# A change to a kernel

A Trainium2 kernel in Tile for eight cores. Each change is traced through the code before it is run; then its result is given, and at the end why.

## The inputs

From the reference program:

~~~python
kernel_name = 'mk_decoder_preln_d1_seqx_r2_ff607e'
~~~

The reference program's inputs, by name, type and shape, before any split over the cores:

~~~text
x: bfloat16 [16, 256, 512]
ctx_1024: bfloat16 [16, 256, 512]
L0_attn_W_in: bfloat16 [2048, 512]
L0_attn_conv_w: bfloat16 [1024, 4]
L0_attn_conv_b: bfloat16 [1024]
L0_attn_W_xproj: bfloat16 [33, 1024]
L0_attn_A_log: bfloat16 [16]
L0_attn_D_param: bfloat16 [1024]
L0_attn_W_out: bfloat16 [512, 1024]
L0_xattn_Wq: bfloat16 [512, 512]
L0_xattn_bq: bfloat16 [512]
L0_xattn_Wk: bfloat16 [512, 512]
L0_xattn_bk: bfloat16 [512]
L0_xattn_Wv: bfloat16 [512, 512]
L0_xattn_bv: bfloat16 [512]
L0_xattn_Wo: bfloat16 [512, 512]
L0_xattn_bo: bfloat16 [512]
L0_ffn_Wr: bfloat16 [512, 8]
L0_ffn_br: bfloat16 [8]
L0_ffn_W1: bfloat16 [8, 512, 2048]
L0_ffn_b1: bfloat16 [8, 2048]
L0_ffn_W2: bfloat16 [8, 2048, 512]
L0_ffn_b2: bfloat16 [8, 512]
~~~

## The kernel

This version passes the check below. Parts that the changes do not touch are left out, as marked.

~~~python
import concourse.bass as bass
import concourse.tile as tile
from concourse import mybir
from concourse.libnrt import PhysicalAddress, get_dma_mask_from_physical, logical_to_physical_core_id
from concourse.masks import make_identity
ALL = ("core_a", "core_b", "hbm")
F32 = mybir.dt.float32
BF = mybir.dt.bfloat16
I32 = mybir.dt.int32
U32 = mybir.dt.uint32
OP = mybir.AluOpType
AF = mybir.ActivationFunctionType
X = mybir.AxisListType.X
# ... lines 14 to 25 left out
def kernel(tc, ins, outs):
    nc = tc.nc
    V, S, G, T = nc.vector, nc.scalar, nc.gpsimd, nc.tensor
    out = outs[0]
    cnt = [0]
    def evac(o, i):
        cnt[0] += 1
        if cnt[0] % 2:
# ... lines 34 to 39 stand in the diff
        sh[axis] = n
        return a.broadcast_to(sh)
    main = tc.sbuf_pool(name="main", bufs=1)
    dram = tc.tile_pool(name="dram", bufs=1, space=bass.MemoryType.DRAM)
    with main as mp, dram as dp:
        midp = tc.sbuf_pool(name="mid", bufs=1)
        mid = midp.__enter__()
        ident = mp.tile([128, 128], BF, name="ident")
        make_identity(nc, ident[:])
        ones = mp.tile([1, 512], BF, name="ones")
        G.memset(ones[:], 1.0)
        ones128 = mp.tile([128, 128], BF, name="ones128")
        G.memset(ones128[:], 1.0)
        zer = mid.tile([128, 2048], BF, name="zer")
# ... lines 54 to 60 stand in the diff
        G.memset(bmask[:], 1.0)
        G.affine_select(out=bmask[:], in_=bmask[:], pattern=[[-16, 8], [0, 32]], compare_op=OP.is_ge, fill=0.0,
                        base=0, channel_multiplier=1)
        G.affine_select(out=bmask[:], in_=bmask[:], pattern=[[16, 8], [0, 32]], compare_op=OP.is_ge, fill=0.0,
                        base=15, channel_multiplier=-1)
        sel = mid.tile([128, 8, 32], F32, name="sel")
        G.memset(sel[:], 0.0)
        G.tensor_copy(out=sel[:, :, 15:16], in_=bmask[:, :, 0:1])
        cmask = mid.tile([128, 2, 256], F32, name="cmask")
        G.memset(cmask[:], 1.0)
        G.affine_select(out=cmask[:], in_=cmask[:], pattern=[[-128, 2], [1, 256]], compare_op=OP.is_ge, fill=0.0,
                        base=0, channel_multiplier=-1)
        iota8 = mp.tile([128, 8], F32, name="iota8")
        G.iota(iota8[:], pattern=[[1, 8]], base=0, channel_multiplier=0, allow_small_or_imprecise_dtypes=True)
        iotab = mp.tile([128, 128], BF, name="iotab")
        G.iota(iotab[:], pattern=[[1, 128]], base=1, channel_multiplier=0, allow_small_or_imprecise_dtypes=True)
        iota16 = mid.tile([128, 16], F32, name="iota16")
        G.iota(iota16[:], pattern=[[1, 16]], base=1, channel_multiplier=0, allow_small_or_imprecise_dtypes=True)
        steps = mp.tile([128, 4, 16], F32, name="steps")
        for it in range(4):
            G.tensor_scalar(out=steps[:, it, :], in0=iota16[:], scalar1=16.0 ** -(it + 1), scalar2=None, op0=OP.mult)
        thr6 = mp.tile([128, 6], F32, name="thr6")
        G.iota(thr6[:], pattern=[[128, 6]], base=1, channel_multiplier=0, allow_small_or_imprecise_dtypes=True)
        G.memset(thr6[:, 5:6], float(CAP + 1))
        vals = mp.tile([128, 32, 4], F32, name="vals")
# ... lines 86 to 95 stand in the diff
        bqk = mid.tile([128, 2, 4], BF, name="bqk")
        bvo = mid.tile([1, 2, 512], BF, name="bvo")
        Wr = mp.tile([128, 4, 8], BF, name="Wr")
        br = mp.tile([1, 8], BF, name="br")
        WA = mid.tile([128, 8, 1536], BF, name="WA")
# ... lines 101 to 104 left out
        def wt_all(w, k):
            h, o = (k // 4, 1024 + (k % 4) * 128) if w == "out" else (k // 2, OFF[w] + (k % 2) * 128)
            return WA[:].rearrange("p (m h) f -> p m h f", h=2)[:, :, h, o:o + 128]
        def m4(ps):
            return ps.rearrange("p (m q) -> p m q", m=4)
        x1 = mid.tile([128, 4, 512], F32, name="x1")
# ... lines 111 to 115 left out
        bad = mp.tile([128, 4], F32, name="bad")
        recs = mid.tile([128, 8, 8], F32, name="recs")
        mhalf = mp.tile([128, 2], F32, name="mhalf")
        G.memset(mhalf[:], -0.5)
        G.memset(vaug[:, :, :, 32:33], 1.0)
# ... lines 121 to 133 stand in the diff
            for i, j in enumerate(js):
                V.tensor_scalar(out=dst[:, j, :], in0=src[:, j, :], scalar1=mv[:, i, 0:1], scalar2=rs[:, i:i + 1], op0=OP.subtract, op1=OP.mult)
        def act_T(dstT, src, ps, tiles=range(4), eng=None):
            for j in tiles:
                tp = ps.tile([128, 4, 128], BF, name="tp")
                for k in range(4):
                    T.transpose(out=tp[:, k, :], in_=src[:, j, k * 128:(k + 1) * 128], identity=ident[:])
                dst = dstT[:, :, j * 128:(j + 1) * 128]
                if eng is S:
                    S.copy(out=dst, in_=tp[:])
                elif eng is V:
                    V.tensor_copy(out=dst, in_=tp[:])
                else:
                    evac(dst, tp[:])
        with tc.sbuf_pool(name="pa", bufs=1) as pa, tc.psum_pool(name="psT", bufs=3) as psT, tc.psum_pool(name="psM", bufs=5) as psM:
            def load(o, i):
                nc.sync.dma_start(out=o, in_=i)
            ctr = pa.tile([128, 4, 512], BF, name="ctr")
            cw = pa.tile([128, 8, 4], BF, name="cw")
            cbb = pa.tile([128, 8], BF, name="cbb")
            Db = pa.tile([128, 8], BF, name="Db")
            alb = pa.tile([128, 1], BF, name="alb")
            Wxr = pa.tile([33, 1024], BF, name="Wxr")
            wnr = pa.tile([128, 2, 512], BF, name="wnr")
            war = pa.tile([128, 4, 256], BF, name="war")
            wor = pa.tile([128, 512], BF, name="wor")
            with nc.allow_non_contiguous_dma(reason="small"):
                load(wnr[:], ins["L0_attn_W_in"][:, :].rearrange("(u p) d -> p u d", p=128))
                load(xs[:], ins["x"][:, :, :].rearrange("b t d -> (b t) d").rearrange("(j p) d -> p j d", p=128))
                for i, w in enumerate("kvqo"):
                    load(war[:, i, :], ins["L0_xattn_W" + w][:, :])
                load(wor[:], ins["L0_attn_W_out"][:, :])
                load(ctr[:], ins["ctx_1024"][:, :, :].rearrange("b t d -> (b t) d").rearrange("(i p) d -> p i d", p=128))
                load(cw[:], ins["L0_attn_conv_w"][:, :].rearrange("(c p) k -> p c k", p=128))
                load(bqk[:, 1, :], ins["L0_xattn_bk"][:].rearrange("(c p) -> p c", p=128))
                load(cbb[:], ins["L0_attn_conv_b"][:].rearrange("(c p) -> p c", p=128))
                load(Wxr[:], ins["L0_attn_W_xproj"][:, :])
                for i in range(8):
                    load(alb[16 * i:16 * i + 16, :], ins["L0_attn_A_log"][:].rearrange("(s o) -> s o", o=1))
                load(Db[:], ins["L0_attn_D_param"][:].rearrange("(c p) -> p c", p=128))
                load(bvo[:, 0, :], ins["L0_xattn_bv"][:].rearrange("(o d) -> o d", o=1))
                load(bqk[:, 0, :], ins["L0_xattn_bq"][:].rearrange("(c p) -> p c", p=128))
                load(bvo[:, 1, :], ins["L0_xattn_bo"][:].rearrange("(o d) -> o d", o=1))
                load(Wr[:], ins["L0_ffn_Wr"][:, :].rearrange("(k p) e -> p k e", p=128))
                load(br[:], ins["L0_ffn_br"][:].rearrange("(o d) -> o d", o=1))
                load(b1[:], ins["L0_ffn_b1"][0].rearrange("(c p) -> p c", p=128))
                load(b2[:], ins["L0_ffn_b2"][:, :])
            WinT = pa.tile([128, 8, 4, 256], BF, name="WinT")
            wnm = pa.tile([128, 1024], BF, name="wnm")
            wam = pa.tile([128, 1536], BF, name="wam")
            with tc.high_priority():
                tp = psT.tile([128, 8, 128], BF, name="tp")
# ... lines 186 to 192 stand in the diff
                        T.transpose(out=tp[:, 2 * i + k, :], in_=war[:, i, k * 128:(k + 1) * 128], identity=ident[:])
                V.tensor_copy(out=wam[:, 0:1024], in_=tp[:].rearrange("p a q -> p (a q)"))
                tp = psT.tile([128, 8, 128], BF, name="tp")
                for k in range(4):
                    T.transpose(out=tp[:, k, :], in_=wor[:, k * 128:(k + 1) * 128], identity=ident[:])
                V.tensor_copy(out=wam[:, 1024:1536], in_=tp[:, 0:4, :].rearrange("p a q -> p (a q)"))
            with tc.collective(replica_groups=GROUPS, shared_outs=[WinT[:], WA[:]], sems=2) as cl:
                n1 = cl.remote_dma_broadcast_einops(WinT[:].rearrange("p r k o -> p r (k o)"), wnm[:], remote_sem=cl.sems[0], repeat="R p f -> S p R f")
                n2 = cl.remote_dma_broadcast_einops(WA[:], wam[:], remote_sem=cl.sems[1], repeat="R p f -> S p R f")
                cl.wait_inc(cl.sems[0], n1, acquire=[WinT[:]])
# ... lines 203 to 219 stand in the diff
                        continue
                    if c < 4:
                        S.mul(diag[:, c, k, :], ident[:], cwf[:, c, k:k + 1])
                    else:
                        G.tensor_scalar(out=diag[:, c, k, :], in0=ident[:], scalar1=cwf[:, c, k:k + 1], scalar2=None, op0=OP.mult)
            G.memset(zer[:], 0.0)
# ... lines 226 to 232 stand in the diff
            S.activation(out=Ac[:], in_=alb[:], func=AF.Exp)
            V.tensor_scalar(out=Ac[:], in0=Ac[:], scalar1=-1.0, scalar2=None, op0=OP.mult)
            V.tensor_scalar(out=bad[:, 2:3], in0=Ac[:], scalar1=-25.0, scalar2=None, op0=OP.is_ge)
            xp = pa.tile([128, 8, 2, 260], BF, name="xp")
            V.memset(xp[:, :, :, 0:4], 0.0)
            sz = mid.tile([128, 8, 512], BF, name="sz")
            xc = pa.tile([128, 8, 512], BF, name="xc")
            xd = mid.tile([128, 8, 512], BF, name="xd")
            xct = mid.tile([128, 4, 1024], BF, name="xct")
            mxc = mid.tile([128, 10], F32, name="mxc")
            mxj = mid.tile([128, 512], BF, name="Lm")
            cacc = [pa.tile([128, 512], F32, name=f"cacc{i}") for i in range(2)]
            def conv(c):
                if c in DVE_CONV:
                    ps2 = cacc[c // 2 % 2]
                    av = ps2[:].rearrange("p (b t) -> p b t", b=2)
                    V.tensor_scalar(out=av, in0=xp[:, c, :, 1:257], scalar1=cwf[:, c, 0:1], scalar2=None, op0=OP.mult)
                    for k in range(1, 4):
                        V.scalar_tensor_tensor(out=av, in0=xp[:, c, :, 1 + k:257 + k], scalar=cwf[:, c, k:k + 1], in1=av, op0=OP.mult, op1=OP.add)
                else:
                    ps2 = psM.tile([128, 512], F32, name="mm")
                    for k in range(4):
                        T.matmul(ps2[:].rearrange("p (b t) -> p b t", b=2), lhsT=diag[:, c, k, :], rhs=xp[:, c, :, 1 + k:257 + k],
                                 start=k == 0, stop=k == 3)
# ... lines 257 to 268 stand in the diff
                S.activation(out=sz[:, c, :], in_=ps[:], func=AF.Silu)
                conv(c)
            tpx = psT.tile([128, 8, 64], BF, name="tp")
            for c in range(8):
# ... lines 273 to 287 stand in the diff
            dt = pa.tile([128, 512], F32, name="dt")
            la = mid.tile([128, 512], F32, name="la")
            Bb = mid.tile([128, 512], F32, name="Bb")
            an = pa.tile([128, 2], F32, name="an")
            tmp = pa.tile([128, 512], F32, name="tmp")
            cum = pa.tile([128, 512], F32, name="cum")
            eL = pa.tile([128, 512], F32, name="eL")
# ... lines 295 to 301 stand in the diff
                S.activation(out=dt[:], in_=dt[:], func=AF.Exp)
# ... lines 303 to 328 stand in the diff
                    T.matmul(m4(ps[:]), lhsT=ctT[:, k, m * 128:(m + 1) * 128], rhs=wt_all("v", k), start=k == 0, stop=False)
                T.matmul(ps[:], lhsT=ones[:, 0:128], rhs=bvo[:, 0, :], start=False, stop=True)
                S.copy(out=vaug[:, m, :, 0:32], in_=ps[:].rearrange("p (h d) -> p h d", d=32))
        with tc.sbuf_pool(name="late", bufs=1, side="right") as lp:
            W1 = lp.tile([128, 4, 2048], BF, name="W1")
# ... lines 334 to 338 left out
            G.memset(xg[:], 0.0)
# ... lines 340 to 344 left out
            nc.sync.dma_start(out=W1[:], in_=ins["L0_ffn_W1"][0].rearrange("(k p) h -> p k h", p=128))
            nc.sync.dma_start(out=W2[:], in_=ins["L0_ffn_W2"][0].rearrange("(k p) h -> p k h", p=128))
            with tc.sbuf_pool(name="pb", bufs=1) as pb, tc.sbuf_pool(name="pe", bufs=4) as pe, \
                    tc.psum_pool(name="psS", bufs=2) as psS, tc.psum_pool(name="psO", bufs=1) as psO, \
                    tc.psum_pool(name="psM2", bufs=2) as psM, tc.psum_pool(name="psT2", bufs=1) as psT:
                cc = pb.tile([128, 4, 512], BF, name="cc")
                ccT = pb.tile([128, 4, 512], BF, name="ccT")
# ... lines 352 to 355 left out
                V.tensor_scalar(out=bqf[:], in0=bqk[:, 0, :], scalar1=isq, scalar2=None, op0=OP.mult)
                def scan_y(b):
                    bs = halves[b]
                    for kt in range(2):
                        ps = psM.tile([128, 512], F32, name="mm")
                        T.matmul(ps[:, 0:256], lhsT=Rm[:, b * 256 + kt * 128:b * 256 + kt * 128 + 128], rhs=Lm[:, bs], start=True, stop=True)
                        V.tensor_tensor(out=MT[:, b, kt, :], in0=ps[:, 0:256], in1=cmask[:, kt, :], op=OP.mult)
                    for c2 in range(4):
                        ps = psM.tile([128, 512], F32, name="mm")
                        for q in range(2):
                            c = 2 * c2 + q
                            T.matmul(ps[:, q * 256:q * 256 + 256], lhsT=xct[:, 2 * b, c * 128:(c + 1) * 128], rhs=MT[:, b, 0, :], start=True, stop=False)
                            T.matmul(ps[:, q * 256 + 128:q * 256 + 256], lhsT=xct[:, 2 * b + 1, c * 128:(c + 1) * 128], rhs=MT[:, b, 1, 128:256], start=False, stop=True)
# ... lines 369 to 389 stand in the diff
                    V.tensor_scalar(out=bad[:, 1:2], in0=bad[:, 1:2], scalar1=mxc[:, 9:10], scalar2=98.0, op0=OP.mult, op1=OP.is_le)
                def k_proj(m):
                    ps = psM.tile([128, 512], F32, name="mm")
                    for k in range(4):
                        T.matmul(ps[:], lhsT=wt("k", k, m), rhs=ctT[:, k, :], start=k == 0, stop=k == 3)
                    S.activation(out=kT[:, m, :], in_=ps[:], func=AF.Identity, bias=bkf[:, m:m + 1])
                def q_proj(b):
                    act_T(x1nT, x1n, psT, tiles=(2 * b, 2 * b + 1), eng=S)
                    for m2 in range(2):
                        ps = psM.tile([128, 512], F32, name="mm")
                        for q in range(2):
                            m = 2 * m2 + q
                            for k in range(4):
                                T.matmul(ps[:, q * 256:q * 256 + 256], lhsT=wt("q", k, m), rhs=x1nT[:, k, halves[b]], start=k == 0, stop=k == 3)
                            V.tensor_scalar(out=qT[:, m, halves[b]], in0=ps[:, q * 256:q * 256 + 256], scalar1=isq, scalar2=bqf[:, m:m + 1], op0=OP.mult, op1=OP.add)
                def wo(j):
                    act_T(ccT, cc, psT, tiles=(j,), eng=V)
                    ps = psM.tile([128, 512], F32, name="mm")
                    for m in range(4):
                        T.matmul(m4(ps[:]), lhsT=ccT[:, m, j * 128:(j + 1) * 128], rhs=wt_all("o", m), start=m == 0, stop=False)
                    T.matmul(ps[:], lhsT=ones[:, 0:128], rhs=bvo[:, 1, :], start=False, stop=True)
# ... lines 411 to 437 stand in the diff
                    V.tensor_copy(out=lg[:, j, :], in_=ps[:, 0:8])
                    V.max(out=mx[:, j, :], in_=lg[:, j, :])
                    V.max_index(out=mi[:, j, :], in_max=mx[:, j, :], in_values=lg[:, j, :])
                def attention(b, fill):
                    def scores(n):
                        hg, rp = n // 2, n % 2
                        sc = psS.tile([128, 2, 512], F32, name="sc")
                        for kt in range(2):
                            for ri in range(2):
                                r = rp * 2 + ri
                                T.matmul(sc[:, ri, kt * 256:kt * 256 + 256],
                                         lhsT=kT[32 * r:32 * r + 32, hg, b * 256 + kt * 128:b * 256 + kt * 128 + 128],
                                         rhs=qT[32 * r:32 * r + 32, hg, halves[b]], start=True, stop=True)
                        ex = pe.tile([128, 2, 512], BF, name="ex")
                        S.activation(out=ex[:], in_=sc[:], func=AF.Exp)
                        return ex
                    ex = scores(0)
                    po = None
                    for n in range(8):
                        nxt = scores(n + 1) if n < 7 else None
                        for f in fill.get(n, ()):
                            f()
                        hg, rp = n // 2, n % 2
                        if rp == 0:
                            po = psO.tile([128, 2, 4, 33], F32, name="po")
                        for ri in range(2):
                            for qt in range(2):
                                for kt in range(2):
                                    T.matmul(po[:, qt, rp * 2 + ri, :], lhsT=ex[:, ri, kt * 256 + qt * 128:kt * 256 + qt * 128 + 128],
                                             rhs=vaug[:, 2 * b + kt, n * 2 + ri, :], start=kt == 0, stop=kt == 1)
                        ex = nxt
                        if rp == 1:
                            rec = recs[:, 4 * b + hg, :].rearrange("p (q h) -> p q h", q=2)
                            V.reciprocal(out=rec, in_=po[:, :, :, 32])
# ... lines 472 to 479 stand in the diff
                    xch = fb.tile([128, 2, 8, 128], BF, name="xch")
                    pr = fb.tile([128, 3, 2, 16, 16], F32, name="pr")
                    for t in range(256):
                        if t % 128 == 0:
                            for b in range(2):
                                for c0 in (0, 4):
                                    tp = psT.tile([128, 4, 128], BF, name="tp")
                                    for c in range(4):
                                        T.transpose(out=tp[:, c, :], in_=xct[:, 2 * b + t // 128, (c0 + c) * 128:(c0 + c + 1) * 128], identity=ident[:])
                                    V.tensor_copy(out=xch[:, b, c0:c0 + 4, :], in_=tp[:])
                        if t % 16 == 0:
                            with nc.allow_non_contiguous_dma(reason="16 tokens of a state"):
                                for w in range(3):
                                    for b in range(2):
                                        nc.sync.dma_start(out=pr[:, w, b], in_=bc(pdr[w, :, b * 256 + t:b * 256 + t + 16], 0, 128))
                            S.activation(out=pr[:, 0], in_=pr[:, 0], func=AF.Exp)
                        a_, b_, c_ = (bc(pr[:, w, :, :, t % 16], 2, 8) for w in range(3))
                        V.tensor_tensor(out=H[:], in0=H[:], in1=a_, op=OP.mult)
                        V.tensor_tensor(out=h2[:], in0=bc(xch[:, :, :, t % 128], 3, 16), in1=b_, op=OP.mult)
                        V.tensor_tensor(out=H[:], in0=H[:], in1=h2[:], op=OP.add)
                        V.tensor_scalar(out=H[:], in0=H[:], scalar1=-100.0, scalar2=100.0, op0=OP.max, op1=OP.min)
                        V.tensor_tensor(out=h2[:], in0=H[:], in1=c_, op=OP.mult)
                        with nc.allow_low_precision(reason="y feeds a bf16 matmul"):
                            V.tensor_reduce(out=y2[:, :, :].rearrange("p c (b t) -> p b c t", b=2)[:, :, :, t], in_=h2[:], axis=X, op=OP.add)
                    for c in range(8):
                        V.tensor_tensor(out=y2[:, c, :], in0=y2[:, c, :], in1=sz[:, c, :], op=OP.mult)
                        V.tensor_tensor(out=y2[:, c, :], in0=y2[:, c, :], in1=xd[:, c, :], op=OP.add)
                def attention_exact(b, fb):
                    for n in range(16):
                        hg, r = n // 4, n % 4
                        for qt in range(2):
                            q0 = b * 256 + qt * 128
                            sc = psS.tile([128, 2, 512], F32, name="sc")
                            T.matmul(sc[:, 0, 0:256], lhsT=qT[32 * r:32 * r + 32, hg, q0:q0 + 128], rhs=kT[32 * r:32 * r + 32, hg, halves[b]], start=True, stop=True)
                            nm = fb.tile([128, 1], F32, name="nm")
                            V.tensor_reduce(out=nm[:], in_=sc[:, 0, 0:256], axis=X, op=OP.max)
                            V.tensor_scalar(out=nm[:], in0=nm[:], scalar1=-1.0, scalar2=None, op0=OP.mult)
                            P = fb.tile([128, 256], BF, name="P")
                            S.activation(out=P[:], in_=sc[:, 0, 0:256], func=AF.Exp, bias=nm[:, 0:1])
                            tp = psT.tile([128, 4, 128], BF, name="tp")
                            for kt in range(2):
                                T.transpose(out=tp[:, kt, :], in_=P[:, kt * 128:kt * 128 + 128], identity=ident[:])
                            PT = fb.tile([128, 2, 128], BF, name="PT")
                            V.tensor_copy(out=PT[:], in_=tp[:, 0:2, :])
                            po = psO.tile([128, 2, 4, 33], F32, name="po")
                            for kt in range(2):
                                T.matmul(po[:, 0, 0, :], lhsT=PT[:, kt, :], rhs=vaug[:, 2 * b + kt, n, :], start=kt == 0, stop=kt == 1)
                            V.reciprocal(out=nm[:], in_=po[:, 0, 0, 32:33])
                            V.tensor_scalar(out=cc[:, 2 * b + qt, n * 32:n * 32 + 32], in0=po[:, 0, 0, 0:32], scalar1=nm[:, 0:1], scalar2=None, op0=OP.mult)
                scan_y(0)
                out_proj(0)
                out_proj(1)
                k_proj(0)
                scan_y(1)
                k_proj(1)
                k_proj(2)
# ... lines 536 to 542 stand in the diff
                with tc.high_priority():
                    rf = recs[:].rearrange("p a c -> p (a c)")
                    V.tensor_scalar(out=rcl[:], in0=rf, scalar1=1e-30, scalar2=1e15, op0=OP.max, op1=OP.min)
                    V.tensor_tensor(out=rcl[:], in0=rcl[:], in1=rf, op=OP.is_equal)
                    V.tensor_reduce(out=bad[:, 0:1], in_=rcl[:], axis=X, op=OP.min)
                    V.tensor_tensor(out=bad[:, 1:2], in0=bad[:, 1:2], in1=bad[:, 2:3], op=OP.mult)
                    V.tensor_tensor(out=okb[:], in0=bad[:, 0:1], in1=bad[:, 1:2], op=OP.mult)
                    psf = psO.tile([128, 2, 4, 33], F32, name="po")
                    T.matmul(psf[:, 0, 0, 0:1], lhsT=ones128[:], rhs=okb[:], start=True, stop=True)
                    V.tensor_copy(out=flag[:], in_=psf[:, 0, 0, 0:1])
                wo_tail((2, 3))
                route(2)
                route(3)
                good = nc.values_load(flag[0:1, 0:1], min_val=0, max_val=128)
                with tc.If(good < 128, preferred_fallthrough_block=False):
                    with tc.sbuf_pool(name="fb", bufs=1) as fb:
# ... lines 559 to 564 left out
                        for j in range(4):
                            wo(j)
                            route(j)
            lm = lp.tile([128, 4, 8], F32, name="lm")
            V.tensor_tensor(out=lm[:], in0=mx[:], in1=mx[:, :, 0:1].broadcast_to([128, 4, 8]), op=OP.subtract)
            S.activation(out=lm[:], in_=lm[:], func=AF.Exp)
            sm = lp.tile([128, 4], F32, name="sm")
            V.tensor_reduce(out=sm[:], in_=lm[:], axis=X, op=OP.add)
            V.reciprocal(out=sm[:], in_=sm[:])
            g2 = lp.tile([128, 4, 2], F32, name="g2")
            V.tensor_tensor(out=g2[:], in0=lm[:, :, 0:2], in1=bc(sm[:], 2, 2), op=OP.mult)
# ... lines 576 to 578 left out
            for k in range(2):
                V.tensor_tensor(out=ge2[:, k], in0=bc(iota8[:], 2, 4), in1=bc(mif[:, :, k], 1, 8), op=OP.is_equal)
                V.tensor_tensor(out=ge2[:, k], in0=ge2[:, k], in1=bc(g2[:, :, k], 1, 8), op=OP.mult)
            V.tensor_tensor(out=gx[:], in0=ge2[:, 0], in1=ge2[:, 1], op=OP.add)
            midp.__exit__(None, None, None)
            with tc.sbuf_pool(name="pc", bufs=1) as pc:
                with tc.collective(replica_groups=GROUPS, shared_outs=[gm[:], xall[:]], sems=2) as cl:
                    sg, sx = cl.sems
                    n1 = cl.remote_dma_broadcast_einops(gm[:], gx[:], remote_sem=sg, rearrange="R P S F -> S P R F")
                    n2 = cl.remote_dma_broadcast_einops(xall[:, :].rearrange("(q j) d -> q (j d)", j=4), x3[:].rearrange("p j d -> p (j d)"),
                                                        remote_sem=sx, repeat="R p c -> S (R p) c")
# ... lines 590 to 592 left out
                with psC as psC:
# ... lines 594 to 596 left out
                    for it in range(4):
                        step = 16.0 ** -(it + 1)
                        cmp = pc.tile([128, 16, 32], BF, name=f"cmp{it}")
                        V.scalar_tensor_tensor(out=cmp[:], in0=bc(g, 1, 16), scalar=lo[:, 0:1], in1=bc(steps[:, it, :], 2, 32), op0=OP.subtract, op1=OP.is_ge)
                        ct = pc.tile([128, 16], BF, name=f"ct{it}")
                        with nc.allow_low_precision(reason="counts up to 32"):
                            V.tensor_reduce(out=ct[:], in_=cmp[:], axis=X, op=OP.add)
# ... lines 604 to 607 left out
                        V.tensor_scalar(out=cf_[:], in0=pk[:], scalar1=CAP - 0.5, scalar2=0.0, op0=OP.is_ge, op1=OP.add, accum_out=mt[:])
                        lo2 = pc.tile([128, 1], F32, name=f"lo{it}")
                        V.scalar_tensor_tensor(out=lo2[:], in0=mt[:], scalar=step, in1=lo[:], op0=OP.mult, op1=OP.add)
                        lo = lo2
                    hi = pc.tile([128, 1], F32, name="hi")
                    V.tensor_scalar(out=hi[:], in0=lo[:], scalar1=16.0 ** -4, scalar2=None, op0=OP.add)
# ... lines 614 to 616 left out
                    V.scalar_tensor_tensor(out=cls[:, 1, :], in0=g, scalar=lo[:, 0:1], in1=cls[:, 0, :], op0=OP.is_ge, op1=OP.subtract)
# ... lines 618 to 660 left out
                with tc.psum_pool(name="psT5", bufs=2) as psT, tc.psum_pool(name="psM5", bufs=4) as psM, tc.sbuf_pool(name="pd", bufs=1) as pd:
# ... lines 662 to 666 left out
                    for a in range(5):
                        tp = psT.tile([128, 4, 128], BF, name="tp")
# ... lines 669 to 676 left out
                            ps = psM.tile([128, 512], F32, name="mm")
# ... lines 678 to 686 left out
                    def w2_tile(h, a, earlier, after=None):
                        cs = slice(256 * h, 256 * h + 256)
                        n = min(128, CAP - a * 128)
                        ps = psM.tile([128, 256], F32, name="mm")
# ... lines 691 to 694 left out
                        if after is not None:
                            tc.add_manual_dep(ev.ins, after.ins.name, mybir.DependencyInfo(mybir.DependencyClass.NoSync, mybir.DependencyReason.SCHED_ONLY))
# ... lines 697 to 706 left out
                    def to_rank0(cl, q):
                        h, j0, j1 = parts[q]
                        cs = slice(256 * h, 256 * h + 256)
                        for arm in tc.SwitchCoreId([mybir.EngineType.Pool, mybir.EngineType.SP, mybir.EngineType.Activation], n=128):
                            rank = arm.logical % 8
                            if rank:
                                src = arm.pa.phys
                                dst = PhysicalAddress.from_phys(logical_to_physical_core_id(arm.logical - rank, 0, trn_type="TRN2"))
                                mask = get_dma_mask_from_physical(src, dst.phys)
                                cl.remote_dma(fa[q][:, rank - 1, :], fin[q][:].rearrange("p j d -> p (j d)"), remote_sem=cl.sems[2 + q], pid=dst.pnc,
                                              routing_id=dst.rid, dma_engine_mask=mask, local_sem=cl.sems[5])
# ... lines 718 to 750 left out
                        ps = psM.tile([128, 2, 256], F32, name="mm")
# ... lines 752 to 761 left out
~~~

## The check

Each version is built for the chip and then run in the instruction-level simulator with its race detector on. The run must end, and the outputs must be finite and agree with the reference within bounds. A version can fail by a data race, a semaphore race, a deadlock, NaN or inf, wrong values, a read of memory that it has not written, or a refusal by the build. The simulator fills memory that was never written with NaN and refuses most reads of bytes that still belong to an earlier tile. Tile gives a tile its slot at its first write; tiles of one tag take their slots in the order in which the code first writes them, while other ready work may be reordered; a deadlock over slots is found when the kernel is built.

## Change 1, to the kernel above

~~~diff
--- before.py
+++ after.py
@@ -34,6 +34,8 @@
             V.tensor_copy(out=o, in_=i)
         else:
             S.copy(out=o, in_=i)
+    def after(a, b):
+        tc.add_manual_dep(a.ins, b.ins.name, mybir.DependencyInfo(mybir.DependencyClass.NoSync, mybir.DependencyReason.SCHED_ONLY))
     def bc(ap, axis, n):
         a = ap.unsqueeze(axis)
         sh = list(a.shape)
@@ -54,7 +56,7 @@
         umo = mp.tile([128, 128], BF, name="umo")
         G.affine_select(out=umo[:], in_=ones128[:], pattern=[[-1, 128]], compare_op=OP.is_ge, fill=0.0,
                         base=0, channel_multiplier=1)
-        V.tensor_scalar(out=umo[:], in0=umo[:], scalar1=-1.0, scalar2=None, op0=OP.mult)
+        late_setup = [lambda: V.tensor_scalar(out=umo[:], in0=umo[:], scalar1=-1.0, scalar2=None, op0=OP.mult)]
         zc = mp.tile([128, 64], F32, name="zc")
         V.memset(zc[:], 0.0)
         bmask = mid.tile([128, 8, 32], F32, name="bmask")
@@ -86,10 +88,10 @@
         tok = mid.tile([128, 32], I32, name="tok")
         toh = mid.tile([128, 32], I32, name="toh")
         G.iota(tok[:].rearrange("p (r j) -> p r j", j=4), pattern=[[512, 8], [1, 4]], base=64, channel_multiplier=4)
-        V.tensor_scalar(out=toh[:], in0=tok[:], scalar1=6, scalar2=None, op0=OP.arith_shift_right)
-        V.tensor_scalar(out=tok[:], in0=tok[:], scalar1=63, scalar2=None, op0=OP.bitwise_and)
-        V.tensor_copy(out=vals[:, :, 0], in_=toh[:])
-        V.tensor_copy(out=vals[:, :, 1], in_=tok[:])
+        late_setup.append(lambda: V.tensor_scalar(out=toh[:], in0=tok[:], scalar1=6, scalar2=None, op0=OP.arith_shift_right))
+        late_setup.append(lambda: V.tensor_scalar(out=tok[:], in0=tok[:], scalar1=63, scalar2=None, op0=OP.bitwise_and))
+        late_setup.append(lambda: V.tensor_copy(out=vals[:, :, 0], in_=toh[:]))
+        late_setup.append(lambda: V.tensor_copy(out=vals[:, :, 1], in_=tok[:]))
         xs = mid.tile([128, 4, 512], BF, name="xs")
         b1 = mp.tile([128, 16], BF, name="b1")
         b2 = mp.tile([1, 512], BF, name="b2")
@@ -121,13 +123,15 @@
         ydr = [dp.tile([4096, 256], BF, name=f"ydr{h}") for h in range(2)]
         xall = dp.tile([4096, 512], BF, name="xall")
         pdr = dp.tile([3, 16, 512], F32, name="pdr")
-        def ln(dst, src, pool, js):
+        def ln(dst, src, pool, js, order=None):
             n = len(js)
             st = pool.tile([128, 2, 6], F32, name="st", bufs=2)
             mv = pool.tile([128, 2, 2], F32, name="mv", bufs=3)
             rs = pool.tile([128, 2], F32, name="rs", bufs=3)
             for i, j in enumerate(js):
-                V.bn_stats(out=st[:, i, :], in_=src[:, j, :])
+                first = V.bn_stats(out=st[:, i, :], in_=src[:, j, :])
+                if order is not None:
+                    after(first, order)
                 V.bn_aggr(out=mv[:, i, :], in_=st[:, i, :])
             V.tensor_scalar(out=rs[:, 0:n], in0=mv[:, 0:n, 1], scalar1=1e-5, scalar2=None, op0=OP.add)
             G.tensor_tensor(out=rs[:, 0:n], in0=rs[:, 0:n], in1=mhalf[:, 0:n], op=OP.pow)
@@ -186,7 +190,7 @@
                 for k in range(4):
                     for u in range(2):
                         T.transpose(out=tp[:, 2 * k + u, :], in_=wnr[:, u, k * 128:(k + 1) * 128], identity=ident[:])
-                V.tensor_copy(out=wnm[:], in_=tp[:].rearrange("p a q -> p (a q)"))
+                wev = V.tensor_copy(out=wnm[:], in_=tp[:].rearrange("p a q -> p (a q)"))
                 tp = psT.tile([128, 8, 128], BF, name="tp")
                 for i in range(4):
                     for k in range(2):
@@ -203,17 +207,17 @@
                 cl.wait_inc(cl.sems[1], n2, acquire=[WA[:]])
             ctT = mid.tile([128, 4, 512], BF, name="ctT")
             bkf = mid.tile([128, 4], F32, name="bkf")
-            V.tensor_copy(out=bkf[:], in_=bqk[:, 1, :])
+            late_setup.append(lambda: V.tensor_copy(out=bkf[:], in_=bqk[:, 1, :]))
             xn = pa.tile([128, 4, 512], BF, name="xn")
             xnT = pa.tile([128, 4, 512], BF, name="xnT")
             for j in (0, 2):
-                ln(xn, xs, pa, (j, j + 1))
+                ln(xn, xs, pa, (j, j + 1), wev)
                 act_T(xnT, xn, psT, tiles=(j, j + 1))
             act_T(ctT, ctr, psT)
             DVE_CONV = (1, 3, 5)
             diag = pa.tile([128, 8, 4, 128], BF, name="diag")
             cwf = pa.tile([128, 8, 4], F32, name="cwf")
-            V.tensor_copy(out=cwf[:], in_=cw[:])
+            after(V.tensor_copy(out=cwf[:], in_=cw[:]), wev)
             for c in range(8):
                 for k in range(4):
                     if c in DVE_CONV:
@@ -226,7 +230,7 @@
             for h in range(8):
                 load(ydr[h % 2][h // 2 * 1024:(h // 2 + 1) * 1024, :].rearrange("(p j) d -> p (j d)", j=8), zer[:])
             cb = pa.tile([128, 8], F32, name="cb")
-            V.tensor_copy(out=cb[:], in_=cbb[:])
+            after(V.tensor_copy(out=cb[:], in_=cbb[:]), wev)
             Dp = pa.tile([128, 8], F32, name="Dp")
             V.tensor_copy(out=Dp[:], in_=Db[:])
             Ac = pa.tile([128, 1], F32, name="Ac")
@@ -257,12 +261,17 @@
                 S.activation(out=xc[:, c, :], in_=ps2[:], func=AF.Silu, bias=cb[:, c:c + 1])
                 V.tensor_scalar(out=mxj[:], in0=xc[:, c, :], scalar1=0.3, scalar2=0.3, op0=OP.max, op1=OP.max, accum_out=mxc[:, c:c + 1])
                 G.tensor_scalar(out=xd[:, c, :], in0=xc[:, c, :], scalar1=Dp[:, c:c + 1], scalar2=None, op0=OP.mult)
+            xevs = []
             for c in range(8):
                 us = slice(c % 2 * 128, c % 2 * 128 + 128)
                 ps = psM.tile([128, 512], F32, name="mm")
                 for k in range(4):
                     T.matmul(ps[:], lhsT=WinT[:, c // 2, k, us], rhs=xnT[:, k, :], start=k == 0, stop=k == 3)
-                V.tensor_copy(out=xp[:, c, :, 4:260], in_=ps[:].rearrange("p (b t) -> p b t", b=2))
+                xev = V.tensor_copy(out=xp[:, c, :, 4:260], in_=ps[:].rearrange("p (b t) -> p b t", b=2))
+                if c == 0:
+                    for f in late_setup:
+                        after(f(), xev)
+                xevs.append(xev)
                 ps = psM.tile([128, 512], F32, name="mm")
                 for k in range(4):
                     T.matmul(ps[:], lhsT=WinT[:, 4 + c // 2, k, us], rhs=xnT[:, k, :], start=k == 0, stop=k == 3)
@@ -273,15 +282,14 @@
                 T.transpose(out=tpx[:, c, 0:33], in_=Wxr[:, c * 128:(c + 1) * 128], identity=ident[0:33, 0:33])
             Wx = pa.tile([128, 8, 3, 128], BF, name="Wx")
             for w in range(2):
-                V.tensor_copy(out=Wx[:, :, w, :].rearrange("p c (i s) -> p c i s", i=8), in_=bc(tpx[:, :, 16 * w:16 * w + 16], 2, 8))
-            V.tensor_copy(out=Wx[:, :, 2, :], in_=tpx[:, :, 32:33].broadcast_to([128, 8, 128]))
-            psd = []
-            for w in (2, 0, 1):
+                after(V.tensor_copy(out=Wx[:, :, w, :].rearrange("p c (i s) -> p c i s", i=8), in_=bc(tpx[:, :, 16 * w:16 * w + 16], 2, 8)), xevs[4 + 2 * w])
+            after(V.tensor_copy(out=Wx[:, :, 2, :], in_=tpx[:, :, 32:33].broadcast_to([128, 8, 128])), xevs[2])
+            def xproj(w):
                 ps = psM.tile([128, 512], F32, name="mm")
                 for c in range(8):
                     T.matmul(ps[:], lhsT=Wx[:, c, w, :], rhs=xc[:, c, :], start=c == 0, stop=c == 7)
-                psd.append(ps)
-            pdt, pB, pC = psd
+                return ps
+            pdt = xproj(2)
             eal = mid.tile([128, 512], F32, name="eal")
             zf = pa.tile([128, 256], F32, name="zf")
             G.memset(zf[:], 0.0)
@@ -295,7 +303,7 @@
             eR = pa.tile([128, 512], F32, name="eR")
             Rm = mid.tile([128, 512], BF, name="Rm")
             Lm = mxj
-            Cs = zer[:].bitcast(F32)[:, 0:512]
+            pCm = zer[:].bitcast(F32)[:, 0:512]
             halves = [slice(b * 256, b * 256 + 256) for b in range(2)]
             with tc.high_priority():
                 V.tensor_scalar(out=dt[:], in0=pdt[:], scalar1=20.0, scalar2=None, op0=OP.min)
@@ -303,26 +311,32 @@
                 S.activation(out=dt[:], in_=dt[:], func=AF.Ln, bias=1.0)
                 V.tensor_scalar(out=dt[:], in0=dt[:], scalar1=0.001, scalar2=0.1, op0=OP.max, op1=OP.min)
                 V.tensor_scalar(out=la[:], in0=dt[:], scalar1=Ac[:, 0:1], scalar2=-20.0, op0=OP.mult, op1=OP.max)
+                prev = None
                 for b, bs in enumerate(halves):
-                    V.tensor_tensor_scan(out=cum[:, bs], data0=la[:, bs], data1=zf[:], initial=0.0, op0=OP.add, op1=OP.add)
-                    V.tensor_tensor(out=tmp[:, bs], in0=cum[:, bs], in1=sel[:].rearrange("p i u -> p (i u)"), op=OP.mult)
-                    V.tensor_reduce(out=an[:, b:b + 1], in_=tmp[:, bs], axis=X, op=OP.add)
-                    V.tensor_scalar(out=eL[:, bs], in0=cum[:, bs], scalar1=an[:, b:b + 1], scalar2=40.0, op0=OP.subtract, op1=OP.min)
+                    first = V.tensor_tensor_scan(out=cum[:, bs], data0=la[:, bs], data1=zf[:], initial=0.0, op0=OP.add, op1=OP.add)
+                    if prev is not None:
+                        after(first, prev)
+                    V.scalar_tensor_tensor(out=tmp[:, bs], in0=cum[:, bs], scalar=1.0, in1=sel[:].rearrange("p i u -> p (i u)"),
+                                           op0=OP.mult, op1=OP.mult, accum_out=an[:, b:b + 1])
                     V.tensor_scalar(out=eR[:, bs], in0=cum[:, bs], scalar1=an[:, b:b + 1], scalar2=-40.0, op0=OP.subtract, op1=OP.max)
-                    S.activation(out=eL[:, bs], in_=eL[:, bs], func=AF.Exp)
+                    prev = V.tensor_scalar(out=eL[:, bs], in0=cum[:, bs], scalar1=an[:, b:b + 1], scalar2=40.0, op0=OP.subtract, op1=OP.min)
                     S.activation(out=eR[:, bs], in_=eR[:, bs], func=AF.Exp, scale=-1.0)
-                    G.tensor_tensor(out=eL[:, bs], in0=eL[:, bs], in1=bmask[:].rearrange("p i u -> p (i u)"), op=OP.mult)
-                    V.tensor_tensor(out=Bb[:, bs], in0=pB[:, bs], in1=dt[:, bs], op=OP.mult)
-                    V.tensor_scalar(out=Bb[:, bs], in0=Bb[:, bs], scalar1=-10.0, scalar2=10.0, op0=OP.max, op1=OP.min)
-                    V.tensor_tensor(out=Rm[:, bs], in0=Bb[:, bs], in1=eR[:, bs], op=OP.mult)
-                    V.tensor_tensor(out=Lm[:, bs], in0=pC[:, bs], in1=eL[:, bs], op=OP.mult)
-            S.activation(out=eal[:], in_=la[:], func=AF.Exp)
-            S.copy(out=Cs, in_=pC[:])
+                    elast = S.activation(out=eL[:, bs], in_=eL[:, bs], func=AF.Exp)
             for i in range(4):
                 tp = psT.tile([128, 8, 128], BF, name="tp")
                 for c in range(8):
                     T.transpose(out=tp[:, c, :], in_=xc[:, c, i * 128:(i + 1) * 128], identity=ident[:])
                 S.copy(out=xct[:, i, :], in_=tp[:].rearrange("p c q -> p (c q)"))
+            pB = xproj(0)
+            pC = xproj(1)
+            with tc.high_priority():
+                for b, bs in enumerate(halves):
+                    V.tensor_tensor(out=Bb[:, bs], in0=pB[:, bs], in1=dt[:, bs], op=OP.mult)
+                    V.tensor_scalar(out=Bb[:, bs], in0=Bb[:, bs], scalar1=-10.0, scalar2=10.0, op0=OP.max, op1=OP.min)
+                    V.tensor_tensor(out=Rm[:, bs], in0=eR[:, bs], in1=Bb[:, bs], op=OP.mult)
+                    V.tensor_tensor(out=pCm[:, bs], in0=pC[:, bs], in1=bmask[:].rearrange("p i u -> p (i u)"), op=OP.mult)
+                    V.tensor_tensor(out=Lm[:, bs], in0=eL[:, bs], in1=pCm[:, bs], op=OP.mult)
+            after(S.activation(out=eal[:], in_=la[:], func=AF.Exp), elast)
             for m in range(4):
                 ps = psM.tile([128, 512], F32, name="mm")
                 for k in range(4):
@@ -369,21 +383,22 @@
                         cs = slice(2 * c2, 2 * c2 + 2)
                         V.tensor_tensor(out=y2[:, cs, bs], in0=ps[:].rearrange("p (q t) -> p q t", q=2), in1=sz[:, cs, bs], op=OP.mult)
                         V.tensor_tensor(out=y2[:, cs, bs], in0=y2[:, cs, bs], in1=xd[:, cs, bs], op=OP.add)
+                x1ev = {}
                 def out_proj(j):
                     ps = psM.tile([128, 512], F32, name="mm")
                     for c in range(8):
                         T.matmul(m4(ps[:]), lhsT=y2[:, c, j * 128:(j + 1) * 128], rhs=wt_all("out", c), start=c == 0, stop=c == 7)
-                    V.tensor_tensor(out=x1[:, j, :], in0=ps[:], in1=xs[:, j, :], op=OP.add)
+                    x1ev[j] = V.tensor_tensor(out=x1[:, j, :], in0=ps[:], in1=xs[:, j, :], op=OP.add)
                     ln(x1n, x1, mid, (j,))
                 def check_scan():
                     ab = pb.tile([128, 512], F32, name="ab")
                     mdg = pb.tile([128, 128], BF, name="mdg")
-                    V.scalar_tensor_tensor(out=ab[:], in0=Bb[:], scalar=-1.0, in1=Bb[:], op0=OP.mult, op1=OP.max)
+                    after(V.scalar_tensor_tensor(out=ab[:], in0=Bb[:], scalar=-1.0, in1=Bb[:], op0=OP.mult, op1=OP.max), x1ev[2])
                     for bs in halves:
                         V.tensor_tensor_scan(out=ab[:, bs], data0=eal[:, bs], data1=ab[:, bs], initial=0.0, op0=OP.mult, op1=OP.add)
                     V.tensor_reduce(out=bad[:, 1:2], in_=ab[:], axis=X, op=OP.max)
                     V.tensor_reduce(out=mxc[:, 8:9], in_=mxc[:, 0:8], axis=X, op=OP.max)
-                    V.tensor_scalar(out=mdg[:], in0=ident[:], scalar1=mxc[:, 8:9], scalar2=None, op0=OP.mult)
+                    after(V.tensor_scalar(out=mdg[:], in0=ident[:], scalar1=mxc[:, 8:9], scalar2=None, op0=OP.mult), x1ev[2])
                     psx = psM.tile([128, 512], F32, name="mm")
                     T.matmul(psx[:, 0:128], lhsT=ones128[:], rhs=mdg[:], start=True, stop=True)
                     V.tensor_reduce(out=mxc[:, 9:10], in_=psx[:, 0:128], axis=X, op=OP.max)
@@ -411,27 +426,30 @@
                     V.tensor_tensor(out=x2[:, j, :], in0=ps[:], in1=x1[:, j, :], op=OP.add)
                     ln(x3, x2, lp, (j,))
                 wacc = {}
-                def wo_head(j):
-                    tp = psT.tile([128, 4, 128], BF, name="tp")
-                    for m in range(3):
-                        T.transpose(out=tp[:, m, :], in_=cc[:, j, m * 128:(m + 1) * 128], identity=ident[:])
-                    V.tensor_copy(out=ccT[:, 0:3, j * 128:(j + 1) * 128], in_=tp[:, 0:3, :])
-                    wacc[j] = psM.tile([128, 512], F32, name="mm")
-                    T.matmul(wacc[j][:], lhsT=ones[:, 0:128], rhs=bvo[:, 1, :], start=True, stop=False)
-                    for m in range(3):
-                        T.matmul(m4(wacc[j][:]), lhsT=ccT[:, m, j * 128:(j + 1) * 128], rhs=wt_all("o", m), start=False, stop=False)
-                def wo_tail(js):
+                def wo_part(js, ms):
                     tp = psT.tile([128, 4, 128], BF, name="tp")
                     for i, j in enumerate(js):
-                        T.transpose(out=tp[:, i, :], in_=cc[:, j, 384:512], identity=ident[:])
-                    V.tensor_copy(out=ccT[:, 3, 256:512], in_=tp[:, 0:2, :].rearrange("p a q -> p (a q)"))
+                        for q, m in enumerate(ms):
+                            T.transpose(out=tp[:, q * 2 + i, :], in_=cc[:, j, m * 128:(m + 1) * 128], identity=ident[:])
+                    n = len(ms)
+                    V.tensor_copy(out=ccT[:, ms[0]:ms[0] + n, 256:512], in_=tp[:, 0:2 * n, :].rearrange("p (m i) q -> p m (i q)", i=2))
                     for j in js:
-                        T.matmul(m4(wacc[j][:]), lhsT=ccT[:, 3, j * 128:(j + 1) * 128], rhs=wt_all("o", 3), start=False, stop=True)
+                        if ms[0] == 0:
+                            wacc[j] = psM.tile([128, 512], F32, name="mm")
+                            T.matmul(wacc[j][:], lhsT=ones[:, 0:128], rhs=bvo[:, 1, :], start=True, stop=False)
+                        for m in ms:
+                            T.matmul(m4(wacc[j][:]), lhsT=ccT[:, m, j * 128:(j + 1) * 128], rhs=wt_all("o", m), start=False, stop=m == 3)
+                def wo_tail(js):
+                    wo_part(js, (3,))
+                    for j in js:
                         V.tensor_tensor(out=x2[:, j, :], in0=wacc[j][:], in1=x1[:, j, :], op=OP.add)
                     ln(x3, x2, lp, js)
-                def route(j):
+                def route(j, mid_attention=False):
                     act_T(x3T, x3, psT, tiles=(j,), eng=V)
-                    ps = psM.tile([128, 512], F32, name="mm")
+                    if mid_attention:
+                        ps = psO.tile([128, 2, 4, 33], F32, name="po")[:, 0].rearrange("p h d -> p (h d)")
+                    else:
+                        ps = psM.tile([128, 512], F32, name="mm")
                     for k in range(4):
                         T.matmul(ps[:, 0:8], lhsT=x3T[:, k, j * 128:(j + 1) * 128], rhs=Wr[:, k, :], start=k == 0, stop=False)
                     T.matmul(ps[:, 0:8], lhsT=ones[:, 0:128], rhs=br[:], start=False, stop=True)
@@ -472,8 +490,12 @@
                             V.tensor_tensor(out=cc[:, 2 * b:2 * b + 2, hg * 128:hg * 128 + 128].rearrange("p q (h d) -> p q h d", d=32),
                                             in0=po[:, :, :, 0:32], in1=bc(rec, 3, 32), op=OP.mult)
                 def scan_exact(fb):
-                    for w, t_ in enumerate((la, Bb, Cs)):
+                    for w, t_ in enumerate((la, Bb)):
                         nc.sync.dma_start(out=pdr[w, :, :], in_=t_[0:16, :])
+                    for b in range(2):
+                        for i in range(8):
+                            ts = slice(b * 256 + 32 * i, b * 256 + 32 * i + 32)
+                            nc.sync.dma_start(out=pdr[2, :, ts], in_=pCm[16 * i:16 * i + 16, ts])
                     H = fb.tile([128, 2, 8, 16], F32, name="H")
                     V.memset(H[:], 0.0)
                     h2 = fb.tile([128, 2, 8, 16], F32, name="h2")
@@ -536,7 +558,7 @@
                 k_proj(3)
                 q_proj(0)
                 attention(0, {0: [lambda: out_proj(2)], 1: [lambda: out_proj(3)], 3: [check_scan], 5: [lambda: q_proj(1)]})
-                attention(1, {0: [lambda: wo(0)], 1: [lambda: wo(1)], 3: [lambda: route(0)], 5: [lambda: route(1)], 7: [lambda: wo_head(2), lambda: wo_head(3)]})
+                attention(1, {0: [lambda: wo(0)], 1: [lambda: wo(1)], 4: [lambda: route(0, True), lambda: wo_part((2, 3), (0, 1))], 6: [lambda: route(1, True)], 7: [lambda: wo_part((2, 3), (2,))]})
                 rcl = pb.tile([128, 64], F32, name="rcl")
                 flag = pb.tile([128, 1], I32, name="flag")
                 okb = pb.tile([128, 1], BF, name="okb")
~~~

### Trace

1. Hunks in order.
- `after(a, b)`: new helper, a NoSync scheduling edge.
- `umo` negation, `toh`, `tok`, two `vals` copies and (later) the `bkf` copy become lambdas in `late_setup`.
- `ln` gains `order`; `wev` names the copy into `wnm`; the `cwf` and `cb` copies get edges.
- Projection loop: `xevs` is filled and `late_setup` runs at c == 0. `Wx` copies get edges. `xproj(w)` replaces the `psd` loop (tag "mm", 5 slots).
- `Cs` becomes `pCm`, the same bytes of `zer`. The scan preparation uses `scalar_tensor_tensor` with `accum_out`; the mask moves from `eL` to `pCm`; pB and pC move below the `xct` transposes.
- `x1ev`, and two edges in `check_scan`.
- `wo_head`/`wo_tail` become `wo_part` (tags "tp" 1 slot, "mm" 2 slots). `route` may use tag "po" (1 slot).
- `scan_exact` fills `pdr[2]` with 16 DMAs. The fill table of `attention(1)` changes.

2. Can an edge close a cycle? The call already in the code, `tc.add_manual_dep(ev.ins, after.ins.name, ...)`, puts the later instruction first, and the helper keeps that order. Each second argument exists before the first: `wev` before `ln`, `cwf` and `cb`; `xev` before each `f()`; `xevs[4]`, `xevs[6]`, `xevs[2]` after eight appends; `prev` from the first half; `elast` before `eal`. `x1ev[2]` is set by `out_proj(2)` at n=0 of `attention(0)`, and `check_scan` runs at n=3. Both ends sit on one engine each time: Vector, except `eal`/`elast` on Scalar. All edges therefore point backward in program order. `w2_tile` has its own parameter `after`, which shadows the helper there only.

3. Does a reader come before the deferred writes? `toh` reads `tok` before the bitwise_and, since the list keeps the order, and `vals` reads follow both. `bkf` is read by `k_proj`, after the loop. `umo` and `vals` have no printed reader ahead of c == 0; lines 101-104 and 111-115 are left out, and the printed lines around them deal with tiles and views. The lambdas bind names late, but `tok`, `toh`, `umo`, `vals`, `bkf`, `bqk` are not rebound in the printed lines.

4. Slots in the first phase. `psM` has 5 and `psT` 3. After the loop `pdt` takes an "mm" slot and is read by the first `dt` operation. Four `xct` tiles rotate through "tp", each evacuated by Scalar. pB and pC then take "mm" slots and the second block of half loops releases them. Fewer tiles are held at once than when three were open together. The `Wx` copies release `tpx` after `xevs[6]`, which needs only "mm" slots and `xp`, never a later "tp". No circular wait arises.

5. Is the accumulated `an` right? Formerly `tmp = cum * sel`, then an add reduction. Now `V.scalar_tensor_tensor(out=tmp, in0=cum, scalar=1.0, in1=sel, op0=OP.mult, op1=OP.mult, accum_out=an[:, b:b + 1])`. In the kernel's `tensor_scalar` calls, the accumulator follows op1: max for `mxc`, add for `mt`. Were that so here, the product over a row with one nonzero selector would be 0, and `eR` would clip at -40 for long sums. The Trainium skill says that an op may also write its accumulator as a second instruction, but it does not say which reduction this form uses. The usual purpose of a two-tensor form with an accumulator is a sum of products. This remains the one open point. Shapes are legal: [128,256] fp32 SBUF operands from partition 0, `an` [128,1] fp32, distinct from the inputs.

6. Mask move. `bmask` is 1 where p - 16i >= 0 and 15 - p + 16i >= 0, so partitions 16i..16i+15 own columns 32i..32i+31. Old: Lm = pC * (exp * mask). New: `pCm = pC * bmask`, then `Lm = eL * pCm`. Unmasked `eL` is at most exp(40), finite in fp32, so times 0 it gives 0, not NaN. `pC` is the only PSUM input of its instruction; the Trainium skill allows one per Vector instruction.

7. Who else uses the bytes of `pCm`? `zer` has 2048 bf16, 4096 bytes; `pCm` is 512 fp32, 2048 bytes. Eight DMAs read `zer` into `ydr` first. The write of `pCm` through `zer[:].bitcast(F32)` is on the same tile that `Cs` wrote, so the write-after-read is tracked. It may delay Lm, and nothing those DMAs wait for depends on Lm.

8. `scan_exact`. `pdr[2]` needs 16 states by 512 tokens. Half b, block i: `ts` starts at b*256 + 32i, partitions 16i..16i+15, precisely where the mask is 1. First trip 0:32 from partitions 0-15; b=0, i=7: 224:256 from 112-127; last trip 480:512 from 112-127. All 512 columns are written before `pr` reads them, and every DMA row is 32 contiguous fp32.

9. `wo_part((2, 3), (0, 1))` at n=4. Indices q*2+i run 0..3, within `tp[128,4,128]`. The copy is [128,2,256] to `ccT[:, 0:2, 256:512]`. With ms=(2,) or (3,) it is [128,1,256]. `cc` columns for hg 0 and 1 are written at n=1 and n=3, hg 2 at n=5 (needed at n=7), hg 3 at n=7 (needed in `wo_tail`). The stop flag is set only at m == 3, and start comes once, on the bias matmul, in each accumulator's own bank.

10. Does holding both "mm" slots from n=4 deadlock? `wacc[2]` and `wacc[3]` occupy both of `psM2` until `wo_tail`. Users in between: `route(1, True)` at n=6 takes "po"; `wo_part((2,))` allocates only "tp"; `scores` uses "sc"; `psf` uses "po". `route(2)` takes "mm" after the `x2` adds have read both. `route(0, True)` is listed before `wo_part`, and it uses "po" too. No third "mm" tile is needed while both are held.

11. The single "po" slot. At n=4 the fills run before `po = psO.tile(...)`; the previous `po` was last read at n=3 by the reciprocal and the `cc` product. `route(0, True)` writes, copies to `lg`, and then n=4's `po` is first written. n=6 is the same after n=5. Both n are even, so no live `po` is overtaken. The view `[:, 0]` rearranged is [128,132]; columns 0:8 lie in it. Banks: 4 + 1 + 2 + 1 = 8.

12. SBUF: no large tile is added; `eR`, `eL`, `pCm` and `tmp` all existed, so space does not grow.

13. Weighing. Scheduling edges, slots, mask algebra and the fallback copy close. The riskiest new access is the early take of both "mm" slots with `route` on "po", closed by `if mid_attention: ps = psO.tile(...)` at even n only. The remaining doubt is the reduction of `accum_out` in step 5; if it were a product, wrong values would result. The version is expected to pass.

Verdict before the run: it passes the check (chance of passing: 82 in 100).

### Result

The version passed the check.

## Why change 1 passed

A near version produced NaN or inf:

~~~text
concourse.bass_interp.WorkerFailure: Worker process crashed during simulation: 2 (exit code 1), 5 (exit code 1)
Worker 2 raised bass_rust.NonfiniteError: dt.float32@cum_566_set:[[512, 128], [1, 256]]_acted has 5073 nonfinite elements, 15.4815673828125%
(The other workers' errors are in this exception's `raised`, and on stderr.)
~~~

From that version to this one:

~~~diff
--- before.py
+++ after.py
@@ -305,6 +305,4 @@
             Lm = mxj
             pCm = zer[:].bitcast(F32)[:, 0:512]
-            nan = pa.tile([128, 2], F32, name="nan")
-            E40 = 2.3538526683702e17
             halves = [slice(b * 256, b * 256 + 256) for b in range(2)]
             with tc.high_priority():
@@ -321,7 +319,8 @@
                     V.scalar_tensor_tensor(out=tmp[:, bs], in0=cum[:, bs], scalar=1.0, in1=sel[:].rearrange("p i u -> p (i u)"),
                                            op0=OP.mult, op1=OP.mult, accum_out=an[:, b:b + 1])
-                    prev = V.tensor_scalar(out=nan[:, b:b + 1], in0=an[:, b:b + 1], scalar1=-1.0, scalar2=None, op0=OP.mult)
-                    S.activation(out=eR[:, bs], in_=cum[:, bs], func=AF.Exp, scale=-1.0, bias=an[:, b:b + 1])
-                    elast = S.activation(out=eL[:, bs], in_=cum[:, bs], func=AF.Exp, bias=nan[:, b:b + 1])
+                    V.tensor_scalar(out=eR[:, bs], in0=cum[:, bs], scalar1=an[:, b:b + 1], scalar2=-40.0, op0=OP.subtract, op1=OP.max)
+                    prev = V.tensor_scalar(out=eL[:, bs], in0=cum[:, bs], scalar1=an[:, b:b + 1], scalar2=40.0, op0=OP.subtract, op1=OP.min)
+                    S.activation(out=eR[:, bs], in_=eR[:, bs], func=AF.Exp, scale=-1.0)
+                    elast = S.activation(out=eL[:, bs], in_=eL[:, bs], func=AF.Exp)
             for i in range(4):
                 tp = psT.tile([128, 8, 128], BF, name="tp")
@@ -335,7 +334,7 @@
                     V.tensor_tensor(out=Bb[:, bs], in0=pB[:, bs], in1=dt[:, bs], op=OP.mult)
                     V.tensor_scalar(out=Bb[:, bs], in0=Bb[:, bs], scalar1=-10.0, scalar2=10.0, op0=OP.max, op1=OP.min)
-                    V.scalar_tensor_tensor(out=Rm[:, bs], in0=eR[:, bs], scalar=E40, in1=Bb[:, bs], op0=OP.min, op1=OP.mult)
+                    V.tensor_tensor(out=Rm[:, bs], in0=eR[:, bs], in1=Bb[:, bs], op=OP.mult)
                     V.tensor_tensor(out=pCm[:, bs], in0=pC[:, bs], in1=bmask[:].rearrange("p i u -> p (i u)"), op=OP.mult)
-                    V.scalar_tensor_tensor(out=Lm[:, bs], in0=eL[:, bs], scalar=E40, in1=pCm[:, bs], op0=OP.min, op1=OP.mult)
+                    V.tensor_tensor(out=Lm[:, bs], in0=eL[:, bs], in1=pCm[:, bs], op=OP.mult)
             after(S.activation(out=eal[:], in_=la[:], func=AF.Exp), elast)
             for m in range(4):
~~~

The easiest place to break was the exponentials of the scan preparation. `cum` is a running sum of `la` over 256 columns. Its distance from the anchor `an` can therefore be far larger than fp32 `Exp` can take.

The mask that zeroes foreign columns acts after the exponential, as it did before the change: it now multiplies `pC` into `pCm` instead of multiplying `eL`. `eR` is never masked, so every column of `eL` and `eR` must already be finite. Two lines keep them so: `scalar2=-40.0, op0=OP.subtract, op1=OP.max` for `eR` and `scalar2=40.0, op0=OP.subtract, op1=OP.min` for `eL`. Both run before `Exp`, which then yields at most about 2.35e17. For `eL`, times a masked 0 in `pCm`, that is 0.

The near version gave `cum` to `Exp` directly, with the anchor as bias, and clamped afterwards with `scalar=E40` and `op0=OP.min`. The minimum would have repaired an infinity, but the simulator refuses the result of the activation itself: `cum_566_set` ... `_acted` has 5073 nonfinite elements of 128 × 256 = 32768, that is 15.48 %. The name and width fit one half of `cum`. Whether `eR` or `eL` was the output is not named; `eR` is likely, being issued first. The deciding rule, that a nonfinite result of an activation fails, comes from the check and the message.

On a chip. No chip run of this version is shown, and a pass in the simulator leaves that open.

The trace in hindsight. Step 6 decided it: "Unmasked `eL` is at most exp(40), finite in fp32, so times 0 it gives 0". It names the clamp's effect for `eL`; it does not treat `eR`, whose clamp at -40 bounds exp(-x) the same way.

Step 5's open doubt is settled as far as the check goes: a product reduction would have made `an` 0, and the values agreed. That step rested on a guess about the accumulator.

Step 13 ranked the two "mm" slots held from n=4 as the riskiest access. Its closing line holds, but the near run broke at the exponentials.

Step 3 relied partly on lines left out.

To carry over. When a mask or clamp is moved past an exponential, check that the exponential's own input is bounded on every column, masked ones included, because a later minimum or a product with zero comes after the nonfinite value has been refused.
